# Timetable accounting for tensor-engine array modes, and the filler matmuls that keep the tensor engine warm

A Trainium2 kernel in raw Bass, reviewed for correctness before it was run.

## The reference

~~~python
import numpy as np
import jax
import jax.numpy as jnp
def _softmax(x, axis=-1):
    return jax.nn.softmax(x, axis=axis)
def _gelu(x):
    return jax.nn.gelu(x, approximate=True)
def _silu(x):
    return jax.nn.silu(x)
def _sigmoid(x):
    return jax.nn.sigmoid(x)
def _layernorm(x, axis=-1, eps=1e-05):
    m = jnp.mean(x, axis=axis, keepdims=True)
    v = jnp.var(x, axis=axis, keepdims=True)
    return (x - m) / jnp.sqrt(v + eps)
def _scatter_add(tgt, idx, src, axis=0):
    return tgt.at[idx].add(src)
def _segment_sum(src, seg, n):
    return jax.ops.segment_sum(src, seg, n)
kernel_name = 'mk_macaron_d1_jaxref_r8_d4f7f5'
def setup_inputs(seed: int=0):
    np.random.seed(seed)
    _w = jnp.asarray
    def _L0_attn_setup():
        import jax, jax.numpy as jnp
        import numpy as np
        import math
        N_HEADS = 16
        def _rope_cache(seq_len, head_dim, dtype):
            half = head_dim // 2
            inv_freq = 1.0 / 10000.0 ** (jnp.arange(half, dtype=jnp.float32) / half)
            t = jnp.arange(seq_len, dtype=jnp.float32)
            freqs = jnp.einsum('t,f->tf', t, inv_freq)
            cos = jnp.repeat(jnp.cos(freqs), 2, axis=-1).astype(dtype)
            sin = jnp.repeat(jnp.sin(freqs), 2, axis=-1).astype(dtype)
            return (cos, sin)
        def _rotate_half(x):
            x1 = x[..., ::2]
            x2 = x[..., 1::2]
            return jnp.stack((-x2, x1), axis=-1).reshape(x.shape)
        key = jax.random.key(seed)
        ks = jax.random.split(key, 5)
        B, T, D = (2, 256, 256)
        s = 1.0 / math.sqrt(D)
        return {'x': jax.random.normal(ks[0], (B, T, D), dtype=jnp.float32), 'Wq': jax.random.normal(ks[1], (D, D), dtype=jnp.float32) * s, 'Wk': jax.random.normal(ks[2], (D, D), dtype=jnp.float32) * s, 'Wv': jax.random.normal(ks[3], (D, D), dtype=jnp.float32) * s, 'Wo': jax.random.normal(ks[4], (D, D), dtype=jnp.float32) * s}
    _L0_attn_in = _L0_attn_setup()
    def _L0_ffn_setup():
        import jax, jax.numpy as jnp
        import numpy as np
        HIDDEN = 256
        INTER = 704
        B, S = (2, 256)
        def _ternary(key, shape):
            return jax.random.randint(key, shape, -1, 2).astype(jnp.float32)
        key = jax.random.key(seed)
        ks = jax.random.split(key, 7)
        x = jax.random.normal(ks[0], (B, S, HIDDEN), dtype=jnp.float32)
        gate_w = _ternary(ks[1], (INTER, HIDDEN))
        up_w = _ternary(ks[2], (INTER, HIDDEN))
        down_w = _ternary(ks[3], (HIDDEN, INTER))
        gate_s = jax.random.uniform(ks[4], (INTER,), minval=0.01, maxval=0.1, dtype=jnp.float32)
        up_s = jax.random.uniform(ks[5], (INTER,), minval=0.01, maxval=0.1, dtype=jnp.float32)
        down_s = jax.random.uniform(ks[6], (HIDDEN,), minval=0.01, maxval=0.1, dtype=jnp.float32)
        return {'x': x, 'gate_w': gate_w, 'up_w': up_w, 'down_w': down_w, 'gate_s': gate_s, 'up_s': up_s, 'down_s': down_s}
    _L0_ffn_in = _L0_ffn_setup()
    _d = {'L0_attn_x': _L0_attn_in['x'], 'L0_attn_Wq': _L0_attn_in['Wq'], 'L0_attn_Wk': _L0_attn_in['Wk'], 'L0_attn_Wv': _L0_attn_in['Wv'], 'L0_attn_Wo': _L0_attn_in['Wo'], 'L0_ffn_gate_w': _L0_ffn_in['gate_w'], 'L0_ffn_up_w': _L0_ffn_in['up_w'], 'L0_ffn_down_w': _L0_ffn_in['down_w'], 'L0_ffn_gate_s': _L0_ffn_in['gate_s'], 'L0_ffn_up_s': _L0_ffn_in['up_s'], 'L0_ffn_down_s': _L0_ffn_in['down_s']}
    _x0 = _d['L0_attn_x']
    _d['L0_attn_x'] = jax.random.normal(jax.random.fold_in(jax.random.key(seed), 1), (4, 1024, 256), dtype=_x0.dtype)
    del _x0
    return _d
def reference(L0_attn_x, L0_attn_Wq, L0_attn_Wk, L0_attn_Wv, L0_attn_Wo, L0_ffn_gate_w, L0_ffn_up_w, L0_ffn_down_w, L0_ffn_gate_s, L0_ffn_up_s, L0_ffn_down_s):
    def _L0_attn_ref(x, Wq, Wk, Wv, Wo):
        import jax, jax.numpy as jnp
        import numpy as np
        import math
        N_HEADS = 16
        def _rope_cache(seq_len, head_dim, dtype):
            half = head_dim // 2
            inv_freq = 1.0 / 10000.0 ** (jnp.arange(half, dtype=jnp.float32) / half)
            t = jnp.arange(seq_len, dtype=jnp.float32)
            freqs = jnp.einsum('t,f->tf', t, inv_freq)
            cos = jnp.repeat(jnp.cos(freqs), 2, axis=-1).astype(dtype)
            sin = jnp.repeat(jnp.sin(freqs), 2, axis=-1).astype(dtype)
            return (cos, sin)
        def _rotate_half(x):
            x1 = x[..., ::2]
            x2 = x[..., 1::2]
            return jnp.stack((-x2, x1), axis=-1).reshape(x.shape)
        B, T, D = x.shape
        H = N_HEADS
        hd = D // H
        def proj(W):
            return (x @ W.T).reshape(B, T, H, hd).transpose(0, 2, 1, 3)
        q, k, v = (proj(Wq), proj(Wk), proj(Wv))
        cos, sin = _rope_cache(T, hd, x.dtype)
        q = q * cos + _rotate_half(q) * sin
        k = k * cos + _rotate_half(k) * sin
        att = jnp.einsum('bhqd,bhkd->bhqk', q, k) / math.sqrt(hd)
        mask = jnp.triu(jnp.full((T, T), -jnp.inf, dtype=att.dtype), k=1)
        att = jax.nn.softmax(att + mask, axis=-1)
        out = jnp.einsum('bhqk,bhkd->bhqd', att, v)
        out = out.transpose(0, 2, 1, 3).reshape(B, T, D)
        return out @ Wo.T
    def _L0_ffn_ref(x, gate_w, up_w, down_w, gate_s, up_s, down_s):
        import jax, jax.numpy as jnp
        import numpy as np
        HIDDEN = 256
        INTER = 704
        B, S = (2, 256)
        def _ternary(key, shape):
            return jax.random.randint(key, shape, -1, 2).astype(jnp.float32)
        b, s, h = x.shape
        xf = x.reshape(b * s, h)
        g = jnp.einsum('th,ih->ti', xf, gate_w) * gate_s
        u = jnp.einsum('th,ih->ti', xf, up_w) * up_s
        hdn = jax.nn.silu(g) * u
        out = jnp.einsum('ti,hi->th', hdn, down_w) * down_s
        return out.reshape(b, s, -1)
    x = L0_attn_x
    x = x + 0.5 * _L0_ffn_ref(_layernorm(x, axis=-1), L0_ffn_gate_w, L0_ffn_up_w, L0_ffn_down_w, L0_ffn_gate_s, L0_ffn_up_s, L0_ffn_down_s)
    x = x + _L0_attn_ref(_layernorm(x, axis=-1), L0_attn_Wq, L0_attn_Wk, L0_attn_Wv, L0_attn_Wo)
    x = x + 0.5 * _L0_ffn_ref(_layernorm(x, axis=-1), L0_ffn_gate_w, L0_ffn_up_w, L0_ffn_down_w, L0_ffn_gate_s, L0_ffn_up_s, L0_ffn_down_s)
    return x
_drawn_inputs = setup_inputs
def setup_inputs(seed=0):
    import zlib
    import numpy as np
    out = dict(_drawn_inputs(seed))
    spreads = {}
    factors = {}
    for name, (base, spread) in spreads.items():
        noise = np.random.default_rng([zlib.crc32(name.encode()), seed]).standard_normal(out[name].shape)
        drawn = base * np.exp(spread * noise) if base else spread * noise
        out[name] = jnp.asarray(drawn.astype(out[name].dtype))
    for name, factor in factors.items():
        out[name] = (out[name] * factor).astype(out[name].dtype)
    return out
~~~

## The kernel before

This version passed the check below.

Parts that the change does not touch are left out, as marked.

~~~python
from contextlib import ExitStack
import numpy as np
import concourse.bass as bass
from concourse import mybir
from concourse.alu_op_type import AluOpType as ALU
F32 = mybir.dt.float32
F32R = mybir.dt.float32r
BF16 = mybir.dt.bfloat16
I32 = mybir.dt.int32
U16 = mybir.dt.uint16
ACT = mybir.ActivationFunctionType
AX = mybir.AxisListType.X
XY = mybir.AxisListType.XY
P = 128
B, T, D = 4, 1024, 256
H, HD = 16, 16
INTER = 704
NT = B * T // P
BT = T // P
NI = 6
GUW = 2 * INTER
NG = 4
GROUPS = B * NG
EPS = 1e-5
BIG = 1e30
GU_COLS = [(0, 384), (384, 768), (768, 1152), (1152, GUW)]
DN_ROWS = [(0, 3), (3, NI)]
VW = 17 * H
QK, PTN, HSLOTS = 3, 3, 8
TURN_POOL = ()
Q_PARTS, K_PARTS = (0, 0, 1), (0, 1, 0)
def gu_part(col):
    return next(i for i, (a, z) in enumerate(GU_COLS) if a <= col < z)
def ld(gr, cc):
    return (f"dma_ld{gr % QK}{cc}", gr, cc)
# ... lines 36 to 58 left out
EMPTIES = {"act_exp": "act_out", "act_o": "act_out", "act_v": "act_out", "act_xh": "act_out", "act_qk": "act_out",
           "act_silu": "act_out", "dve_max": "dve_out", "dve_rope": "dve_out", "dve_xl": "dve_out", "dve_h": "dve_out", "dve_t2": "dve_out",
           "dve_xo": "dve_out"}
INNER = {"dve_va": ("dve_bn", "dve_ag"), "dve_nm": ("dve_mn", "dve_nh", "dve_nl"), "pool_r": ("pool_ts", "pool_tc"), "dve_flagint": ("dve_flagsum",)}
DMAS = {"dma_ld": 4, "dma_zw": 3, "dma_nm": 2, "dma_oc": 2, "dma_on": 2, "dma_sp": 2, "dma_w2": 2}
def s_units(gr):
    out = []
    for c2 in range(2):
        for t in range(4 * c2, 4 * c2 + 4):
            for ch in range(c2 + 1):
                for u in ("a",) if ch == c2 and t % 4 < 2 else (0, 1):
                    out.append((gr, t, ch, u))
    return out
def s_width(t, ch):
# ... lines 73 to 77 left out
def e_skip(c2, j):
    return max(j - 4 * c2, 0) * P
LAG = {"PE": 200, "ACT": 190, "DVE": 150, "POOL": 120, "SP": 1900}
ENGINES = {"pe": "PE", "act": "ACT", "dve": "DVE", "pool": "POOL", "dma": "SP"}
# ... lines 82 to 87 left out
class Timetable:
    def __init__(self):
        self.place, self.ns, self.after, self.room, self.empties, self.mode, self.bytes = {}, {}, {}, {}, {}, {}, {}
        self.slot, self.prior, self.rings = {}, {}, {}
        self.order = {e: [] for e in ("PE", "ACT", "DVE", "POOL", "SP")}
        self.bank, self.emptied, self.began = {}, {}, {}
    def add(self, place, ns, *piece, after=(), room=None, empties=(), mode="full", size=0):
        assert piece not in self.place, piece
        self.place[piece], self.ns[piece], self.after[piece] = place, ns, [x for x in after if x]
        self.room[piece], self.empties[piece], self.mode[piece], self.bytes[piece] = room, empties, mode, size
    def ring(self, name, size, item):
        had = self.rings.setdefault(name, [])
        self.slot[name, item] = len(had) % size
        self.prior[name, item] = had[-size] if len(had) >= size else None
        had.append(item)
    def settle(self):
        left, next_ones = {}, {}
        for piece, after in self.after.items():
            left[piece] = len(set(after))
            for x in set(after):
                assert x in self.place, (piece, x)
                next_ones.setdefault(x, []).append(piece)
        ready = {e: [] for e in self.order}
        number = {piece: n for n, piece in enumerate(self.place)}
        engine = {piece: ENGINES[piece[0].partition("_")[0]] for piece in self.place}
        def offer(piece):
            ready[engine[piece]].append((self.place[piece], number[piece], piece))
        for piece in self.place:
            if not left[piece]:
                offer(piece)
        by_place = sorted((x for x in self.place if engine[x] == "PE"), key=lambda x: self.place[x])
        ends, free = [], dict.fromkeys(self.order, 0.0)
        holders, drain, mode, dma_free, now = [None] * 8, [None] * 8, ["full"], 0.0, 0.0
        def rooms(piece):
            want = self.room[piece]
            if want is None or want[0] == "with":
                return ()
            open_ = [b for b in range(8) if holders[b] is None]
            if len(open_) < want[0]:
                return None
            lone = [b for b in open_ if b - 1 not in open_ and b + 1 not in open_]
            return tuple((lone + [b for b in open_ if b not in lone])[:want[0]])
        def choose(e):
            if e != "PE":
                if not ready[e]:
                    return None
                item = min(ready[e])
                ready[e].remove(item)
                return item[2], ()
            best = None
            held = {kind: sum(h is not None and h[0] == kind for h in holders) for kind in QUOTA}
            first = next((x for x in by_place if x not in self.began), by_place[-1])
            for item in ready[e]:
                if item[0] > self.place[first] + WINDOW or held.get(item[2][0], 0) + 2 > QUOTA.get(item[2][0], 9):
                    continue
                kind = item[2][0]
                cost = item[0] + (0 if ARRAY[self.mode[item[2]]] == ARRAY[mode[0]] else MODE_PLACE) - URGE.get(kind, (0,) * 9)[held.get(kind, 0)]
                if best is None or (cost, item) < best[:2]:
                    got = rooms(item[2])
                    if got is not None:
                        best = (cost, item, got)
            if best is None:
                return None
            ready[e].remove(best[1])
            return best[1][2], best[2]
        todo, spent, warms = len(self.place), [], 0
        def warm():
            last = sum(min(z, now) - max(a, now - WARM_SPAN) for a, z in spent if z > now - WARM_SPAN)
            open_ = [b for b in range(8) if holders[b] is None]
            if ("act_id",) not in warmed or not open_ or last >= WARM_SHARE * WARM_SPAN or not ready_later():
                return None
            b = open_[-1]
            piece = ("pe_warm", warms)
            self.ns[piece], self.mode[piece], self.room[piece], self.empties[piece] = (430 if now < WARM_COLD else 220), mode[0], None, ()
            self.place[piece], self.after[piece] = 0, [("act_id",)]
            number[piece], engine[piece] = len(number), "PE"
            self.bank[piece], self.emptied[piece] = (b,), [drain[b]] if drain[b] else []
            return piece
        def ready_later():
            return any(x not in self.began for x in by_place[-1:])
        warmed = set()
        while todo or ends:
            over = sorted(x for x in ends if x[0] <= now)
            ends = [x for x in ends if x[0] > now]
            for _, _, piece in over:
                if piece == ("act_id",):
                    warmed.add(piece)
                for use in self.empties[piece]:
                    for b in self.bank[use]:
                        holders[b], drain[b] = None, piece
                for x in next_ones.get(piece, ()):
                    left[x] -= 1
                    if not left[x]:
                        offer(x)
            for e in self.order:
                while free[e] <= now:
                    got = choose(e)
                    if got is None and e == "PE":
                        piece = warm()
                        if piece:
                            warms += 1
                            free[e] = now + self.ns[piece]
                            spent.append((now, free[e]))
                            self.order[e].append(piece)
                            self.began[piece] = now
                            break
                    if got is None:
                        break
                    piece, banks = got
                    ns = self.ns[piece]
                    if e == "PE":
                        if self.room[piece] and self.room[piece][0] == "with":
                            self.bank[piece] = self.bank[self.room[piece][1]]
                        elif banks:
                            self.bank[piece] = banks
                            self.emptied[piece] = [drain[b] for b in banks if drain[b]]
                            for b in banks:
                                holders[b] = piece
                            if self.room[piece] == (2,):
                                for hh, b in enumerate(banks):
                                    self.bank[piece + (hh,)] = (b,)
                        change = MODE_NS.get((mode[0], self.mode[piece]), 0)
                        ns += max(change, RELOAD_NS * (free[e] < now))
                        mode[0] = self.mode[piece]
                        ns += WAIT_NS * (len({engine[x] for x in self.emptied.get(piece, ())}) - 1 > 0)
                    free[e] = now + ns
                    if e == "PE":
                        spent[:] = [x for x in spent if x[1] > now - WARM_SPAN] + [(now, now + self.ns[piece] * BUSY[self.mode[piece]])]
                    end = free[e] + LAG[e]
                    if e == "SP":
                        dma_free = max(dma_free, free[e]) + self.bytes[piece] / DMA_RATE
                        end = dma_free + LAG[e]
                    self.order[e].append(piece)
                    self.began[piece] = now
                    ends.append((end, number[piece], piece))
                    todo -= 1
            later = [free[e] for e in self.order if free[e] > now and (ready[e] or e == "PE" and todo)] + [x[0] for x in ends]
            if todo and ends and free["PE"] <= now:
                later.append(now + 100)
            if not later:
                assert not todo, [(p, [x for x in self.after[p] if x not in self.began]) for p in self.place if p not in self.began][:12]
                break
            now = min(later)
        self.length = now
MODE_PLACE, WAIT_NS, DMA_RATE, WINDOW = 1.14, 80, 200.0, 56.5
MODE_NS = {("full", "half"): 170, ("col", "half"): 105, ("half", "full"): 175, ("half", "col"): 117, ("full", "col"): 70, ("col", "full"): 70,
           ("half", "mask"): 23, ("mask", "half"): 82, ("full", "mask"): 186, ("col", "mask"): 126, ("mask", "full"): 214, ("mask", "col"): 145,
           ("mask", "mask"): 103}
RELOAD_NS = 90
AHEAD = 4.3
WARM_SPAN, WARM_SHARE, WARM_COLD = 2700.0, 0.59, 10000.0
BUSY = {"full": 0.92, "half": 0.85, "mask": 0.75, "col": 0.95}
ARRAY = {"full": "full", "half": "half", "mask": "half", "col": "col"}
URGE = {"pe_s": (12, 12, 12, 12, 4, 0, 0), "pe_st": (12, 12, 8, 8, 0, 0, 0)}
QUOTA = {"pe_s": 5, "pe_st": 5}
def x_ready(who, c):
    if who == "f1":
        return [("dma_x00",), ("dma_x02",)] if c == 0 else [(f"dma_x{c}",)]
    if who == "a":
        return [("pool_x", 1, c, 0), ("pool_x", 1, c, 1)]
    return [("dve_xo", c // 2, 2 * (c % 2)), ("dve_xo", c // 2, 2 * (c % 2) + 1)]
def x_users(who, c):
    if who == "a":
        return [("pe_qk", c // 2, c % 2, w, ab) for w in range(2) for ab in range(2)] + [("pe_v", c // 2, c % 2, 3)]
    return [("pe_u", int(who[1]), c, NI - 1)]
def pt_slot_of(c2, j):
    if c2 == 0:
        return (0, 1, 2, 1)[j], (0, 0, 0, 384)[j]
    return (3, 4, 5, 6, 7, 8, 9, 8)[j], (0, 0, 0, 0, 0, 0, 0, 384)[j]
PT_USES = 10
def pt_before(gr, c2, j):
    n = PT_USES * gr + pt_slot_of(c2, j)[0] - PTN
    if n < 0:
        return None
    g, s = divmod(n, PT_USES)
    return ("pe_pv", g, 0 if s < 3 else 1, (0, 1, 1, 0, 0, 1, 1, 2, 3, 3)[s])
def timetable():
    p = Timetable()
    add = p.add
    F = 16.4
    f1 = [12 + F * c + (8 if c else 0) for c in range(9)]
    G = 27.5
    at0 = f1[8] + 4
    A = [at0 + G * gr for gr in range(GROUPS + 2)]
    f2 = [A[GROUPS] + 2 + F * c for c in range(9)]
    def loads():
        n = 0
        for name, size in (("x00", 0.26), ("x02", 0.26), ("rg0", 0.4), ("rg1", 0.4), ("rg2", 0.4), ("rg3", 0.26), ("gs", 0), ("us", 0),
                           ("rd0", 0.4), ("rd1", 0.4), ("x1", 0.5), ("ds", 0.13), ("x2", 0.5), ("rq", 0.8), ("ro", 0.26), ("x3", 0.5),
# ... lines 277 to 284 left out
    def x_pass(who, c, at):
# ... lines 286 to 293 left out
        for kt in range(2):
            add(at + 4, 400, "pe_xT", who, c, kt, after=[("act_xn", who, c), ("act_id",)] + (x_users(*x) if x else []), room=(1,))
            add(at + 5, act_ns(512), "act_xh", who, c, kt, after=[("pe_xT", who, c, kt)] + (x_users(*x) if x else []))
            add(at + 5, dve_ns(512), "dve_xl", who, c, kt, after=[("act_xh", who, c, kt)], empties=[("pe_xT", who, c, kt)])
    def x_in(who, c):
        return [(s, who, c, kt) for kt in range(2) for s in ("act_xh", "dve_xl")]
    def weights():
# ... lines 301 to 303 left out
        add(-20, 100, "dve_flags", after=[("dve_flag", n) for n in range(6)])
        add(-20, 100, "pe_flag", after=[("dve_flags",), ("pool_const",)], room=(1,))
        add(-20, 400, "dve_flagint", after=[("pe_flag",)], empties=[("pe_flag",)])
        add(-20, 1000, "pe_branch", after=[("dve_flagint",)])
        for n, cols in (("q", 1536), ("o", 512)):
# ... lines 309 to 315 left out
    def ffn(ph, c, at):
        who, last = f"f{ph}", []
        def wcopy(col):
            return [(f"dma_wc{gu_part(col)}",)] if ph == 1 else []
        for i in range(NI):
            key = at + 2.25 * i
# ... lines 322 to 324 left out
            g, h = p.prior["G" + who, (ph, c, i)], p.prior["h" + who, (ph, c, i)]
            room = [("pe_dn", ph, h[1], 1, 1)] if h else [("pe_st", GROUPS - 2, 1, 7, "a")] if ph == 2 else []
            first = [("pe_st", GROUPS - 1, 1, 7, "a")] + [("act_exp", GROUPS - 1, 1, 7, "a", hh) for hh in range(2)] if ph == 2 and c == 0 else []
            room += first + ([("dve_h",) + g] if g else [])
            if i < NI - 1:
                add(key, 925, "pe_g", ph, c, i, after=x_in(who, c) + w + room + wcopy(2 * P * i), room=(1,))
            add(key + 1, 925, "pe_u", ph, c, i, after=x_in(who, c) + w + room + wcopy(2 * P * i + P * (i < NI - 1)), room=(1,))
            gate = ("pe_g" if i < NI - 1 else "pe_u", ph, c, i)
            add(key + 1, 586, "act_silu", ph, c, i, after=[gate] + ([("dve_h",) + g] if g else []) + first,
                empties=[gate] if i < NI - 1 else [])
            add(key + 2, 774, "dve_h", ph, c, i, after=[("act_silu", ph, c, i), ("pe_u", ph, c, i)] + ([hl_by(*g)] if g else []),
                empties=[("pe_u", ph, c, i)])
            add(key + 2, 550, "act_hh", ph, c, i, after=[("dve_h", ph, c, i)] + room)
            add(key + 3, pool_ns(512) if i < NI - 1 else dve_ns(512), *hl_by(ph, c, i), after=[("act_hh", ph, c, i)])
            last += [("act_hh", ph, c, i), hl_by(ph, c, i)]
        w = [("pe_branch",)] if ph == 1 else [("dma_w2",)]
        for pr in range(2):
            key = at + F + 1.5 + 5 * pr
            add(key, 1320, "pe_dn", ph, c, pr, 0, after=last + w + [("dma_wc4",), ("dma_wc5",)], room=(1,))
            add(key + 1, 1320, "pe_dn", ph, c, pr, 1, after=[("pe_dn", ph, c, pr, 0)], room=("with", ("pe_dn", ph, c, pr, 0)))
            p.ring("T2" + who, 2, (ph, c, pr))
            t2 = p.prior["T2" + who, (ph, c, pr)]
            add(key + 2, dve_ns(512) + 100, "dve_t2", ph, c, pr,
                after=[("pe_dn", ph, c, pr, 1), ("dma_ds",)] + ([("pool_x",) + t2] if t2 else [("pe_st", GROUPS - 1, 1, 7, "a")] if ph == 2 else []),
                empties=[("pe_dn", ph, c, pr, 0)])
            add(key + 2, pool_ns(512), "pool_x", ph, c, pr, after=[("dve_t2", ph, c, pr)])
            if ph == 2:
# ... lines 352 to 354 left out
    def qkv(b, cc, at, z):
# ... lines 356 to 358 left out
        for w in range(2):
            p.ring("T", 1, (b, cc, w))
            was = p.prior["T", (b, cc, w)]
            for ab in range(2):
                add(key(2 * w + ab), 1385, "pe_qk", b, cc, w, ab, after=x_in("a", c) + [("act_wh", "q"), ("pool_wl", "q")] + ([("pool_zl",) + was] if was else split), room=(1,))
            banks_of = [("pe_qk", b, cc, w, ab) for ab in range(2)]
            free = [("act_zh",) + was, ("pool_zl",) + was] if was else split
            if b in TURN_POOL:
                for ab in range(2):
                    add(key(2 * w + ab), act_ns(512), "act_qk", b, cc, w, ab, after=banks_of[ab:ab + 1] + free, empties=banks_of[ab:ab + 1])
                turned = [("act_qk", b, cc, w, ab) for ab in range(2)]
            else:
                add(key(2 * w + 1), 4 * dve_ns(512), "dve_rope", b, cc, w, after=banks_of + free + [("dma_cos",), ("dma_sin",)], empties=banks_of)
                turned = [("dve_rope", b, cc, w)]
            add(key(2 * w + 1.3), (6 if b in TURN_POOL else 2) * pool_ns(512), "pool_r", b, cc, w, after=turned + [("dma_cos",), ("dma_sin",)])
# ... lines 374 to 376 left out
        for i in range(4):
            pr = i // 2
            room = (1,) if i % 2 == 0 else ("with", ("pe_v", b, cc, i - 1))
            add(key(4 + 0.5 * i), 715, "pe_v", b, cc, i, after=x_in("a", c) + [("act_wh", "q"), ("pool_wl", "q")] + ([("pe_v", b, cc, i - 1)] if i % 2 else [("pool_v1", b % 2)] + ([("pe_pv", NG * (b - 2) + NG - 1, 1, 3)] if b >= 2 else [])), room=room)
            if i % 2:
                add(key(4 + 0.5 * i), act_ns(512) + 60, "act_v", b, cc, pr, after=[("pe_v", b, cc, i), ("pool_v1", b % 2)]
# ... lines 383 to 515 left out
def macaron(nc, x_in, wgu, wd, wqkv, wo, gsc, usc, dsc, ident_in, cos_in, sin_in, mask_in, out):
    ctx = ExitStack()
    with ctx:
# ... lines 519 to 533 left out
        psum = ctx.enter_context(nc.psum_tensor("psum", [P, 8, 512], F32))
        X = place("X", [P, NT, D])
        IDT = place("IDT", [P, P])
        COS = place("COS", [P, T])
        SIN = place("SIN", [P, T])
        DS = place("DS", [P, D])
        GS = place("GS", [P, NI])
        US = place("US", [P, NI])
        EB = place("EB", [P, 2, P], BF16)
        MB = place("MB", [P, P + 64], BF16)
        CST = place("CST", [P, 8])
        NH, ONE, FS = CST[:, 0:4], CST[:, 4:5], CST[0:1, 5:6]
        FL = place("FL", [P, 16])
        FLAG = place("FLAG", [1, 2], I32)
        ST, MV = ([place(f"{n}{i}", [P, 4, s]) for i in range(2)] for n, s in (("ST", 6), ("MV", 2)))
        ROW = place("ROW", [P, 2, 3, 4])
        VE, RS, NB = ([ROW[:, i, n, :] for i in range(2)] for n in range(3))
        NP = [place(f"NP{i}", [P, 2, BT, 4]) for i in range(2)]
        NM = [place(f"NM{i}", [P, 2, 2, 2, 2, 4], F32R) for i in range(2)]
        NMT = [place(f"NMT{i}", [P, 32]) for i in range(2)]
        SU, RC = ([place(f"{n}{i}", [P, 16]) for i in range(2)] for n in ("SU", "RC"))
        ONES = place("ONES", [2, 32], F32R)
        WOH = place("WOH", [P, 2, D], F32R)
        WOL = place("WOL", [P, 2, D], F32R)
        XN = place("XN", [P, 4, D])
        XH = [place(f"XH{i}", [P, 2, 512], F32R) for i in range(2)]
        XL = [place(f"XL{i}", [P, 2, 512], F32R) for i in range(2)]
        w2 = cursor[0]
        WQH = place("WQH", [P, 2, 768], F32R)
        WQL = place("WQL", [P, 2, 768], F32R)
        raw = cursor[0]
        TR = place("TR", [P, 4, 512])
        ZH = place("ZH", [P, 2, 512], F32R)
        ZL = place("ZL", [P, 2, 512], F32R)
        V0 = place("V0", [P, BT * VW + 16])
        qk0 = cursor[0]
        Q = [place("Q0", [P, 2, T], F32R)]
        K = [place("K0", [P, 2, T], F32R)]
        zone = cursor[0]
        at = zone
        for k in (1, 2):
            qks, at = lay(at, (f"Q{k}", [P, 2, T], F32R), (f"K{k}", [P, 2, T], F32R))
            Q.append(qks[0])
            K.append(qks[1])
        PT, at = lay(at, *((f"PT{i}", [P, 2048], F32) for i in range(PTN)))
        (V1,), at = lay(at, ("V1", [P, BT * VW + 16], F32))
        V = [V0, V1]
# ... lines 581 to 583 left out
        OP, _ = lay(oc_at, *((f"{n}{i}", [P, 512], F32R) for i in range(4) for n in ("OL", "OH")))
# ... lines 585 to 588 left out
        for ph, spots in ((1, (zone, None, None)), (2, (w2, qk0, zone))):
            at = None
            got = []
            for spot, items in zip(spots, (big, small, rows)):
                made, at = lay(at if spot is None else spot, *((f"{n}_f{ph}", s, d) for n, s, d in items))
                got.append(made)
            WG[ph], WD[ph] = got[0]
            G[ph], HF[ph], T2[ph] = got[1][0:2], got[1][2:4], got[1][4:6]
            HH[ph], HL[ph] = got[2][0::2], got[2][1::2]
            if ph == 1:
                (xh, xl), _ = lay(at, ("XH2", [P, 2, 512], F32R), ("XL2", [P, 2, 512], F32R))
                XH.append(xh)
                XL.append(xl)
        (RG,), at = lay(raw, ("RG", [P, 2, GUW], F32))
        (RD, RQ, RO, MK), at = lay(qk0, ("RD", [P, NI, D], F32), ("RQ", [P, 2, 768], F32), ("RO", [P, 2, D], F32), ("MK", [P, 448], F32))
        ZD = nc.dram_tensor("zd", (B, 2, 3, 2, 8, H, T), F32, kind="Internal").ap()
        NMD = nc.dram_tensor("nmd", (2, 32, P), F32, kind="Internal").ap()
        OD = nc.dram_tensor("od", (2, P, 512), F32, kind="Internal").ap()
        RD_ = nc.dram_tensor("rd_", (2, 4, 512), F32, kind="Internal").ap()
        WGD = nc.dram_tensor("wgd", (P, 2, GUW), F32, kind="Internal").ap()
        WDD = nc.dram_tensor("wdd", (P, NI, D), F32, kind="Internal").ap()
# ... lines 610 to 614 left out
        dn_src = wd.rearrange("(k p) n -> p k n", p=P)
        plan = timetable()
        slot, prior, emptied = plan.slot, plan.prior, plan.emptied
        done, count, sems = {}, {}, {}
        for name in ("PE", "ACT", "DVE", "POOL", "SP"):
            for piece in plan.order[name]:
                for signal, by in raises(piece):
                    sem = EMPTIES.get(signal, signal)
                    if sem not in sems:
                        sems[sem] = ctx.enter_context(nc.semaphore(sem))
                    count[sem] = count.get(sem, 0) + by
                    done[(signal,) + piece[1:]] = count[sem]
        pe, act, dve, pool, sp = (Engine(n, sems, done) for n in ("PE", "ACT", "DVE", "POOL", "SP"))
        S = sems | {signal: sems[sem] for signal, sem in EMPTIES.items() if sem in sems}
        def bank(*use):
            return psum[:, plan.bank[use][0], :]
        def pair(*use):
            return bank(*use).rearrange("p (a n) -> p a n", a=2)
# ... lines 633 to 657 left out
                wait_weights(e)
        def wait_x_rows(e, who, c):
            was = prior[x_ring(who, c), (who, c)]
            if was:
                for piece in x_users(*was):
                    e.wait_ge(*piece)
        def wait_x_in(e, who, c, kt):
            e.wait_ge("act_xh", who, c, kt)
            e.wait_ge("dve_xl", who, c, kt)
        def wait_gu_weights(e, ph, col):
            if ph == 2:
                e.wait_ge("dma_w2")
            else:
                e.wait_ge(f"dma_wc{gu_part(col)}")
        def h_lanes(i):
            return (slice(0, P), slice(0, P)) if i < NI - 1 else (slice(0, 64), slice(64, P))
        def pt_view(gr, c2, j):
            s, off = pt_slot_of(c2, j)
            w = 512 - e_skip(c2, j)
            return PT[(PT_USES * gr + s) % PTN][:, 4 * off:4 * off + 4 * w].rearrange("p (h n) -> p h n", h=4)
        def shift_parts(gr, c2, part):
            return NM[gr % 2][:, c2, :, part, :, :].rearrange("p a b t -> p t a b")
        def tensor_program(e, todo, general):
            tn = nc.tensor
            def take(piece):
                for was in sorted(emptied.get(piece, ()), key=lambda was: -done[was]):
                    e.wait_ge(*was)
            def three(dst, terms, last):
                for m, (x, w) in enumerate(terms):
                    ins = tn.matmul(dst, x, w, start=(m == 0), stop=(m == len(terms) - 1))
                ins.then_inc(S[last], 1)
            for piece in todo:
                kind, a = piece[0], piece[1:]
                if kind == "pe_warm":
                    e.wait_ge("act_id")
                    take(piece)
                    tn.matmul(bank(*piece)[:, 0:P], IDT[:, :], IDT[:, :], start=True, stop=True)
                elif kind == "pe_xT":
                    who, c, kt = a
                    e.wait_ge("act_id")
                    e.wait_ge("act_xn", who, c)
                    take(piece)
                    for i in range(4):
                        ins = tn.transpose(bank(*piece)[:, i * P:(i + 1) * P], XN[:, i, kt * P:(kt + 1) * P], IDT[:, :])
                    ins.then_inc(S["pe_xT"], 1)
                elif kind in ("pe_g", "pe_u"):
                    ph, c, i = a
                    who = f"f{ph}"
                    k = x_slot(who, c)
                    col = 2 * P * i + (P if kind == "pe_u" and i < NI - 1 else 0)
                    wait_gu_weights(e, ph, col)
                    take(piece)
                    for kt in range(2):
                        wait_x_in(e, who, c, kt)
                        w = WG[ph][:, kt, col:col + P]
                        for m, part in enumerate((XH, XL)):
                            x = part[k][:, kt, :]
                            ins = tn.matmul(bank(*piece), f32(w) if general else w, f32(x) if general else x,
                                            start=(kt + m == 0), stop=(kt + m == 2))
                    ins.then_inc(S[kind], 1)
                elif kind == "pe_flag":
                    e.wait_ge("dve_flags")
                    e.wait_ge("pool_const")
                    take(piece)
                    tn.matmul(bank(*piece)[0:1, 0:6], ONE, FL[:, 8:14], start=True, stop=True).then_inc(S["pe_flag"], 1)
                elif kind == "pe_dn":
                    ph, c, pr, tt = a
                    if tt == 0:
                        take(piece)
                    dst, rows = bank(*piece)[:, tt * D:(tt + 1) * D], slice((2 * pr + tt) * P, (2 * pr + tt + 1) * P)
                    terms = []
                    for i in range(NI):
                        s = slot[f"hf{ph}", (ph, c, i)]
# ... lines 731 to 738 left out
                    for n, (part, i) in enumerate(terms):
                        h, w = part[:, rows], WD[ph][:, i, :]
                        ins = tn.matmul(dst, f32(h) if general else h, f32(w) if general else w, start=(n == 0), stop=(n == len(terms) - 1))
                    ins.then_inc(S["pe_dn"], 1)
                elif kind == "pe_qk":
                    b, cc, w, ab = a
                    c = 2 * b + cc
                    k, cols = x_slot("a", c), slice((2 * w + ab) * P, (2 * w + ab + 1) * P)
                    e.wait_ge("act_wh", "q")
                    e.wait_ge("pool_wl", "q")
# ... lines 749 to 752 left out
                elif kind == "pe_v":
                    b, cc, i = a
                    c = 2 * b + cc
                    k, rows = x_slot("a", c), slice(i * P, (i + 1) * P)
                    e.wait_ge("act_wh", "q")
                    e.wait_ge("pool_wl", "q")
# ... lines 759 to 764 left out
                elif kind == "pe_s":
# ... lines 766 to 771 left out
                    take(piece)
                    o, w = n - P, max(n, 256)
                    for m, p in enumerate((0, 1) if u == "a" else (u,)):
                        for hh in range(2):
                            dst = pair(*piece, hh)[:, p, :] if u == "a" else bank(*piece, hh)[:, 0:w]
                            r = slice(64 * hh, 64 * hh + 48)
                            ins = tn.matmul(dst, Q[k][r, p, t * P:(t + 1) * P], K[k][r, p, ch * 512:ch * 512 + w], start=(m == 0), stop=not diag)
                    for half in range(2 if diag else 0):
                        for hh in range(2):
                            r = slice(64 * hh, 64 * hh + 64)
                            m = MB[r, half * P:half * P + P - 64 * half]
                            if u == "a":
                                dst = pair(*piece, hh)[:, :, o + 64 * half:o + P]
                                m = m.unsqueeze(1).broadcast_to([64, 2, P - 64 * half])
                            else:
                                dst = bank(*piece, hh)[:, o + 64 * half:o + P]
                            ins = tn.matmul(dst, EB[r, half, :], m, start=False, stop=(half == 1))
                    ins.then_inc(S["pe_s"], 1)
                elif kind == "pe_st":
# ... lines 791 to 798 left out
                    for p in ((0, 1) if u == "a" else (u,)):
                        for hh in range(2):
                            r = slice(64 * hh, 64 * hh + 50)
                            dst = pair(*piece, hh)[:, p, :] if u == "a" else bank(*piece, hh)[:, base:512]
                            ins = tn.matmul(dst, K[k][r, p, j * P:(j + 1) * P], Q[k][r, p, 512 * c2 + base:512 * c2 + 512], start=True, stop=True)
                    ins.then_inc(S["pe_st"], 1)
                elif kind == "pe_pv":
# ... lines 806 to 809 left out
                    for j in (2 * jj, 2 * jj + 1):
# ... lines 811 to 817 left out
                        for h in (3, 2, 1, 0):
                            col = VW * j + 17 * (4 * g + h)
                            ins = tn.matmul(bank(*piece)[32 * h:32 * h + 32, skip:512], V[b % 2][:, col:col + 32], pt_view(gr, c2, j)[:, h, :],
                                            start=(j == 0), stop=(j == 4 * c2 + 3))
                    ins.then_inc(S["pe_pv"], 1)
                elif kind == "pe_o":
                    b, t = a
                    c2, rows = t // 4, slice(t % 4 * P, (t % 4 + 1) * P)
                    e.wait_ge("act_wh", "o")
                    e.wait_ge("pool_wl", "o")
# ... lines 828 to 836 left out
        def scalar_program(e):
            sc = nc.scalar
            for piece in plan.order["ACT"]:
                kind, a = piece[0], piece[1:]
                if kind == "act_id":
                    sc.dma_start(IDT[:, :], ident_in).then_inc(S["act_id"], 16)
                elif kind == "act_wh":
                    n = a[0]
# ... lines 845 to 938 left out
        def vector_program(e):
            ve = nc.vector
            for piece in plan.order["DVE"]:
# ... lines 942 to 969 left out
                elif kind == "dve_flag":
# ... lines 971 to 973 left out
                    low = words.bitcast(U16).rearrange("p a (n s) -> p a n s", s=2)[:, :, :, 0]
                    ve.tensor_reduce(out=FL[:, n:n + 1], in_=low, axis=XY, op=ALU.max).then_inc(S["dve_flag"], 1)
                elif kind == "dve_flags":
                    for n in range(6):
# ... lines 978 to 1032 left out
                elif kind == "dve_max":
# ... lines 1034 to 1041 left out
                    else:
                        acc, src = acc[:, 2 * hh + u:2 * hh + u + 1], bank("pe_s", *a)[:, 0:n]
                    ve.tensor_reduce(out=acc, in_=src, axis=AX, op=ALU.max, negate=True).then_inc(S["dve_max"], 1)
                elif kind == "dve_nm":
                    gr, c2 = a
# ... lines 1047 to 1154 left out
        def sync_program(e):
            sy = nc.sync
            for piece in plan.order["SP"]:
# ... lines 1158 to 1280 left out
                elif name == "out":
# ... lines 1282 to 1284 left out
                    sy.dma_start(xdst[:, t:t + 2, :], X[:, t:t + 2, :]).then_inc(sem, 16)
            e.wait_ge(*[x for x in plan.order["SP"] if x[0] == "dma_out"][-1])
        block = ctx.enter_context(nc.Block())
        @block.sync
# ... lines 1289 to 1324 left out
def kernel(**inputs):
# ... lines 1326 to 1367 left out
    args = [nc.dram_tensor(n, v.shape, mybir.dt.from_np(v.dtype), kind="ExternalInput").ap() for n, v in arrays.items()]
    out = nc.dram_tensor("out", (B, T, D), F32, kind="ExternalOutput").ap()
# ... lines 1370 to 1373 left out
~~~

## The change

The change makes the build-time timetable treat filler matmuls like other tensor-engine work: each filler now has an array mode, pays the mode-switch or reload time, and leaves the modelled array in that mode. While the array is working in half-row or column mode, the filler multiplies only 64 rows of the identity, so that it does not force a switch to the full array and back. The flat mode-switch penalty in the piece choice becomes a table keyed by the pair of modes, so that each transition can be tuned separately.

~~~diff
--- before.py
+++ after.py
@@ -140,9 +140,9 @@
             for item in ready[e]:
                 if item[0] > self.place[first] + WINDOW or held.get(item[2][0], 0) + 2 > QUOTA.get(item[2][0], 9):
                     continue
                 kind = item[2][0]
-                cost = item[0] + (0 if ARRAY[self.mode[item[2]]] == ARRAY[mode[0]] else MODE_PLACE) - URGE.get(kind, (0,) * 9)[held.get(kind, 0)]
+                cost = item[0] + MODE_PLACE * MODE_COST.get((ARRAY[mode[0]], ARRAY[self.mode[item[2]]]), 0) - URGE.get(kind, (0,) * 9)[held.get(kind, 0)]
                 if best is None or (cost, item) < best[:2]:
                     got = rooms(item[2])
                     if got is not None:
                         best = (cost, item, got)
@@ -157,9 +157,9 @@
             if ("act_id",) not in warmed or not open_ or last >= WARM_SHARE * WARM_SPAN or not ready_later():
                 return None
             b = open_[-1]
             piece = ("pe_warm", warms)
-            self.ns[piece], self.mode[piece], self.room[piece], self.empties[piece] = (430 if now < WARM_COLD else 220), mode[0], None, ()
+            self.ns[piece], self.mode[piece], self.room[piece], self.empties[piece] = (430 if now < WARM_COLD else 220), FILL[mode[0]], None, ()
             self.place[piece], self.after[piece] = 0, [("act_id",)]
             number[piece], engine[piece] = len(number), "PE"
             self.bank[piece], self.emptied[piece] = (b,), [drain[b]] if drain[b] else []
             return piece
@@ -185,10 +185,12 @@
                     if got is None and e == "PE":
                         piece = warm()
                         if piece:
                             warms += 1
-                            free[e] = now + self.ns[piece]
-                            spent.append((now, free[e]))
+                            ns = self.ns[piece] + max(MODE_NS.get((mode[0], self.mode[piece]), 0), RELOAD_NS * (free[e] < now))
+                            mode[0] = self.mode[piece]
+                            spent.append((now, now + self.ns[piece]))
+                            free[e] = now + ns
                             self.order[e].append(piece)
                             self.began[piece] = now
                             break
                     if got is None:
@@ -233,11 +235,13 @@
 MODE_NS = {("full", "half"): 170, ("col", "half"): 105, ("half", "full"): 175, ("half", "col"): 117, ("full", "col"): 70, ("col", "full"): 70,
            ("half", "mask"): 23, ("mask", "half"): 82, ("full", "mask"): 186, ("col", "mask"): 126, ("mask", "full"): 214, ("mask", "col"): 145,
            ("mask", "mask"): 103}
 RELOAD_NS = 90
+MODE_COST = {("full", "half"): 1, ("col", "half"): 1, ("half", "full"): 1, ("half", "col"): 1, ("full", "col"): 1, ("col", "full"): 1}
 AHEAD = 4.3
 WARM_SPAN, WARM_SHARE, WARM_COLD = 2700.0, 0.59, 10000.0
 BUSY = {"full": 0.92, "half": 0.85, "mask": 0.75, "col": 0.95}
+FILL = {"full": "full", "half": "half", "mask": "half", "col": "half"}
 ARRAY = {"full": "full", "half": "half", "mask": "half", "col": "col"}
 URGE = {"pe_s": (12, 12, 12, 12, 4, 0, 0), "pe_st": (12, 12, 8, 8, 0, 0, 0)}
 QUOTA = {"pe_s": 5, "pe_st": 5}
 def x_ready(who, c):
@@ -690,9 +694,10 @@
                 kind, a = piece[0], piece[1:]
                 if kind == "pe_warm":
                     e.wait_ge("act_id")
                     take(piece)
-                    tn.matmul(bank(*piece)[:, 0:P], IDT[:, :], IDT[:, :], start=True, stop=True)
+                    r = slice(0, P if plan.mode[piece] == "full" else 64)
+                    tn.matmul(bank(*piece)[:, 0:P], IDT[r, :], IDT[r, :], start=True, stop=True)
                 elif kind == "pe_xT":
                     who, c, kt = a
                     e.wait_ge("act_id")
                     e.wait_ge("act_xn", who, c)
~~~

## The check

The check is the build for the chip, then a run in the instruction-level simulator with its race detector on. The run must end, and the outputs must be finite and agree with the reference within bounds. The ways it can end:

A. it passes
B. a data race: two accesses to the same memory (SBUF, PSUM or DRAM) that nothing orders, a PSUM bank conflict among them
C. a semaphore race: a wait that different increments can meet, or an increment or clear that is not ordered with a wait and can change what the wait sees
D. deadlock or hang: instructions wait on each other for ever, whether the build finds the cycle, the simulator stops, or the run times out
E. NaN or inf turns up in an output or on the way
F. wrong values: finite, but they differ from the reference by more than the check allows
G. a read of memory that was never written or still holds another tile's data, or an access out of bounds
H. the build refuses the kernel: no space, an operand or instruction that the hardware rules do not allow, or a check of the builder such as low-precision accumulation
I. the chip stops the program with an error

## The review, before the run

**Cost table.** `ARRAY` has only the values full, half and col, and `MODE_COST` gives 1 to all six unequal pairs. Equal pairs fall to `.get(..., 0)`. The cost is therefore the old expression, 0 or 1.14 before `URGE`. The piece choice changes only because fillers now alter `mode[0]` and `free["PE"]`.

**Filler bookkeeping.** `FILL` covers all four modes, and `mode[0]` starts at "full". `self.mode[piece]` is set inside `warm()` before the new `ns` line reads it. `MODE_NS.get((mode[0], self.mode[piece]), 0)` covers mask to half (82) and col to half (105). Equal modes give 0 or the 90 ns reload. Time still advances, because `free[e] = now + ns` with `ns` at least 220. The emitter reads `plan.mode[piece]`, the same dictionary. `r` is reassigned by each branch that uses it.

**Filler operands.** `IDT[r, :]` with 64 rows gives K=64, M=128, N=128 in fp32, and both operands start at partition 0. The output `bank(*piece)[:, 0:P]` keeps its shape, inside one bank. Matmuls on 48 and 64 rows already exist in `pe_s`, so the builder accepts partial row groups. `IDT` is loaded by `act_id`, and the filler waits for it. The result is never used, so the shorter contraction has no numeric effect.

**Filler bank against earlier readers.** `b` comes from banks with no holder. `self.emptied[piece]` names `drain[b]`, and `take(piece)` waits for it. A filler never lands in an open accumulation group, because such a bank has a holder.

**Filler bank against the next owner.** This deserves the least trust. The old filler used all 128 rows, so any later matmul queued behind it on the array. The new one uses rows 0-63.

With banks 4 and 5 open, the filler takes 5 (`open_[-1]`). A following `pe_s` takes (4, 5), so its `hh=1` matmul on rows 64-111 writes bank 5. No semaphore separates the two, since for bank 5 both wait only for the old drain. The Trainium skill's page "PSUM — Partial Sum Buffer" says different row tiles must not write one bank at the same time.

Two things close the gap in practice. Each `pe_s` or `pe_st` issues `hh=0` first, on the row group that the filler occupies. The skill's page "TensorE: Matmul & The Clock Gate" says matmuls start and end in program order. So `hh=1` starts only after `hh=0`, which queues behind the filler's stream. A detector that treats row groups as unordered streams could still object.

**Written bits.** The filler's `start=True` marks columns 0-127 of a free bank. The next owner's first matmul into each quadrant of each bank also has `start=True`, which clears the bank's bits on the quadrants it writes. In the "a" form the second `p` writes columns whose bits are clear, so it overwrites. This is unchanged.

**Changed order on all engines.** Fillers that cost more move later pieces. `done` is computed from `plan.order`, so thresholds follow any new order. Shared semaphores such as `act_out` and `dve_out` are each raised by one engine. Pieces are offered only when every `after` has ended, so one simulated time line orders all five queues, and waits backed by `after` or `emptied` cannot form a cycle.

The remaining risk is a reuse hazard that `after` omits and the old order happened to hide, most likely among DMA semaphores reused across groups. The visible reuse edges (`p.prior`, `x_users`, `pt_before`) are explicit. The bank rules in `rooms` and `QUOTA` are unchanged, so a stuck timetable is unlikely.

**Space and numerics.** There are no new buffers or semaphores, and the real arithmetic is untouched.

Chances: A 73%, B 15%, C 3%, D 3%, E 1%, F 2%, G 1%, H 2%, I 0%.

Forecast: A.

## The result

The version failed with a data race.

~~~text
PsumBankConflict: PSUM bank conflict (core 0): PE WRITE(psum) and the earlier PE WRITE(psum) both use PSUM bank 7, partitions 0-31, and nothing orders them: the earlier instruction is PE instruction #1381 and engine PE is only synchronized with PE instructions through #1370. PSUM collision: two Tensor Engine matmuls from different row tiles (stationary operands at SBUF partitions 0 and 64, tiling mode 64x128) write the same PSUM bank quadrant (partitions 0-127 and 0-127) without ordering. The PE array runs different row tiles of one tiling mode concurrently; on trn2 this is NRT error 1004 (PSUM_COLLISION) at 4 or more fp32 columns per matmul and silently wrong sums at 1-2 columns. Order the two with a semaphore wait, or put them on different banks. (neuron-cc's scheduler fences such pairs, in a pass concourse does not run; Tile serializes the accesses to each PSUM bank.)
Prior Instruction I-8704 :  PE Matmult wait:S[act_out]>=129 out=[dt.float32@psum_set+3584:[[4096, 128], [1, 128]]] in=[dt.float32@IDT_50_set:[[128, 64], [1, 128]], dt.float32@IDT_50_set:[[128, 64], [1, 128]]] start_tensor_calc=True stop_tensor_calc=True tile_size=(64, 128) tile_position=(0, 0) 
Current Instruction I-8707 :  PE Matmult out=[dt.float32@psum_set+3584:[[4096, 128], [1, 256]]] in=[dt.float32r@Q1_92_set+131328:[[2048, 50], [1, 256]], dt.float32r@K1_93_set+131328:[[2048, 50], [1, 128]]] start_tensor_calc=True stop_tensor_calc=True tile_size=(64, 128) tile_position=(64, 0) 
~~~

## The repair

A later version passed the same check. Against the failing version:

~~~diff
--- before.py
+++ after.py
@@ -120,19 +120,20 @@
         holders, drain, mode, dma_free, now = [None] * 8, [None] * 8, ["full"], 0.0, 0.0
         def rooms(piece):
             want = self.room[piece]
             if want is None or want[0] == "with":
                 return ()
             open_ = [b for b in range(8) if holders[b] is None]
             if len(open_) < want[0]:
                 return None
             lone = [b for b in open_ if b - 1 not in open_ and b + 1 not in open_]
-            return tuple((lone + [b for b in open_ if b not in lone])[:want[0]])
+            some = (lone + [b for b in open_ if b not in lone])[:want[0]]
+            return tuple(sorted(some, key=lambda b: b not in filled))
         def choose(e):
             if e != "PE":
                 if not ready[e]:
                     return None
                 item = min(ready[e])
                 ready[e].remove(item)
                 return item[2], ()
             best = None
             held = {kind: sum(h is not None and h[0] == kind for h in holders) for kind in QUOTA}
@@ -150,28 +151,29 @@
                 return None
             ready[e].remove(best[1])
             return best[1][2], best[2]
         todo, spent, warms = len(self.place), [], 0
         def warm():
             last = sum(min(z, now) - max(a, now - WARM_SPAN) for a, z in spent if z > now - WARM_SPAN)
             open_ = [b for b in range(8) if holders[b] is None]
             if ("act_id",) not in warmed or not open_ or last >= WARM_SHARE * WARM_SPAN or not ready_later():
                 return None
-            b = open_[-1]
+            b = next((b for b in open_ if b in filled), open_[-1])
+            filled.add(b)
             piece = ("pe_warm", warms)
             self.ns[piece], self.mode[piece], self.room[piece], self.empties[piece] = (430 if now < WARM_COLD else 220), FILL[mode[0]], None, ()
             self.place[piece], self.after[piece] = 0, [("act_id",)]
             number[piece], engine[piece] = len(number), "PE"
             self.bank[piece], self.emptied[piece] = (b,), [drain[b]] if drain[b] else []
             return piece
         def ready_later():
             return any(x not in self.began for x in by_place[-1:])
-        warmed = set()
+        warmed, filled = set(), set()
         while todo or ends:
             over = sorted(x for x in ends if x[0] <= now)
             ends = [x for x in ends if x[0] > now]
             for _, _, piece in over:
                 if piece == ("act_id",):
                     warmed.add(piece)
                 for use in self.empties[piece]:
                     for b in self.bank[use]:
                         holders[b], drain[b] = None, piece
@@ -199,18 +201,19 @@
                     ns = self.ns[piece]
                     if e == "PE":
                         if self.room[piece] and self.room[piece][0] == "with":
                             self.bank[piece] = self.bank[self.room[piece][1]]
                         elif banks:
                             self.bank[piece] = banks
                             self.emptied[piece] = [drain[b] for b in banks if drain[b]]
                             for b in banks:
                                 holders[b] = piece
+                                filled.discard(b)
                             if self.room[piece] == (2,):
                                 for hh, b in enumerate(banks):
                                     self.bank[piece + (hh,)] = (b,)
                         change = MODE_NS.get((mode[0], self.mode[piece]), 0)
                         ns += max(change, RELOAD_NS * (free[e] < now))
                         mode[0] = self.mode[piece]
                         ns += WAIT_NS * (len({engine[x] for x in self.emptied.get(piece, ())}) - 1 > 0)
                     free[e] = now + ns
                     if e == "PE":
~~~

## Which parts matter

Each of these was run through the same check:

- only the part of the repair at lines 168 to 168 (from `warmed = set()`) of the failing version: failed with a data race, as before
- the repair without its part at lines 129 to 129 (from `return tuple((lone + [b for b in open_ if b not in lone])[:want[0]])`) of the failing version: failed with a data race, as before
- the repair without its part at lines 159 to 159 (from `b = open_[-1]`) of the failing version: failed with a data race, as before
- the repair without its part at lines 208 to 208 (from `if self.room[piece] == (2,):`) of the failing version: failed with a data race, as before

## Why

**The lines.** The emitter now gives a filler that is not in full mode only half the rows: `r = slice(0, P if plan.mode[piece] == "full" else 64)`. Such a filler runs on the row tile at partition 0, tiling mode 64x128. The filler still takes the highest open bank, `b = open_[-1]`. It carries no `then_inc`, so no wait can name it directly.

**The next owner.** `pe_s` and `pe_st` ask for two banks, one per `hh`. `rooms` lists the lone open banks first and then the others in rising order, and cuts the list to two. `self.bank[piece + (hh,)] = (b,)` gives the second bank to `hh=1`, whose rows start at partition 64. If banks 6 and 7 alone are open, the filler takes 7 and the next two-bank piece takes (6, 7), so `hh=1` writes bank 7. Other open sets can give the same result; which set was open is not shown.

**The message, decoded.** The prior instruction is a filler: `IDT`, 64 rows, position (0, 0), offset 3584 = 7 * 512, so bank 7. The current one reads 50 rows of `Q1` and `K1`, so it is a `pe_st`. Its row length is 2048 and 64 * 2048 = 131072, so offset 131328 is partition 64, column 256.

That gives `p` = 0 and `j` = 2 from `K1`. From `Q1` it gives `512 * c2 + base` = 256, so `c2` = 0. An output 256 columns wide at the start of the bank fits `pair(*piece, hh)[:, p, :]`, the "a" form, with `hh` = 1.

**Why nothing orders them.** `take(piece)` makes the new owner wait for `drain[b]`, the old reader of the bank, for which the filler had also waited. The message says that PE is synchronized only with PE instructions through #1370, and the filler is #1381. Before the change every filler used 128 rows, a different tiling mode from the half-row matmuls. The reported conflict is between row tiles of one mode.

**The repair.** It keeps a set `filled` of open banks that a filler wrote last.
- `sorted(some, key=lambda b: b not in filled)` puts such a bank first, so `hh=0` gets it. `hh=0` runs on a half-row filler's own row tile.
- `b = next((b for b in open_ if b in filled), open_[-1])` sends later fillers to the same bank. With the discard, at most one filled bank exists, so `hh=1` cannot receive a second one.
- `filled.discard(b)` forgets the bank once a real piece takes it. Without it stale entries gather, and the sort can no longer tell which bank the latest filler wrote. That run failed with a data race.

Without the sort the run also failed, and with only the empty set it failed. The run without the part at `b = open_[-1]` also drops `filled.add(b)`, so the set stays empty. It does not show separately that reusing the same bank is needed. Each of the three parts whose removal was run was needed.

This cures the race: a two-bank piece no longer gives `hh=1` a bank that a filler wrote last. It adds no semaphore.

**Not part of the fault.** `MODE_COST` gives the same 0 or 1.14 as before. The added `ns` and `mode[0]` accounting can move pieces in the order and can decide when a filler falls before a two-bank piece. Keeping 128 rows with the new accounting was not run.

## On a chip

It can do harm: the Trainium skill's page "PSUM — Partial Sum Buffer" reports that two TensorE writes from different row tiles of one tiling mode into one bank and quadrant raise error 1004 at four or more fp32 columns, and these two write 128 and 256 columns. Whether this pair really overlaps in time on a chip, with the `hh=0` matmul in between in code order, is not shown.

## The review in hindsight

The review named the cause and chose another letter. It found the filler in `open_[-1]`, the `hh=1` matmul on the second bank, the missing semaphore, and the rule that different row tiles must not write one bank together.

The step that went wrong is "Two things close the gap in practice." It took the order in which matmuls start, with `hh=0` in between, as an order between the filler's writes and those of `hh=1`. Nothing in the code makes that an ordering. The tool states that the array runs different row tiles of one tiling mode concurrently, and asks for a semaphore wait or different banks.

The review then wrote that "A detector that treats row groups as unordered streams could still object". The check is a run under a race detector, so that sentence should have carried the forecast.

Two places in the printed code pointed the same way. The filler has no `then_inc`, so no wait can name it directly, and for this bank the new owner waits only for its old reader. And `self.bank[piece + (hh,)] = (b,)` already gives the two row halves separate banks.

The review's remark that "The bank rules in `rooms` and `QUOTA` are unchanged" was true. The unchanged rule, met by a narrower filler, was the fault.

## What to carry to other kernels

When a matmul is narrowed from the full array to part of its rows, recheck every matmul, earlier or later, into the same PSUM bank that runs on another row tile. A wait for the bank's old reader covers what that reader had itself waited for, not a throwaway matmul issued after it. If a set tracks such banks, entries must also be removed on reuse: the run without the removal still failed.
